# A change to a kernel

A Trainium2 kernel in Tile for eight cores. Each change is traced through the code before it is run; then its result is given, and at the end why.

## The inputs

From the reference program:

~~~python
kernel_name = 'mk_perceiver_d1_seqx_r4_216559'
~~~

The reference program's inputs, by name, type and shape, before any split over the cores:

~~~text
x: bfloat16 [1, 256, 512]
ctx_512: bfloat16 [1, 4096, 128]
L0_xattn_Wq: bfloat16 [2048, 512]
L0_xattn_w_kc_q: bfloat16 [16, 128, 384]
L0_xattn_w_kc_kv: bfloat16 [16, 128, 128]
L0_xattn_W_qr: bfloat16 [16, 384, 64]
L0_xattn_W_kr: bfloat16 [16, 128, 64]
L0_xattn_Wo: bfloat16 [512, 2048]
L0_attn_ln_w: bfloat16 [512]
L0_attn_ln_b: bfloat16 [512]
L0_attn_W_in: bfloat16 [512, 1536]
L0_attn_W_out: bfloat16 [512, 512]
L0_ffn_w1: bfloat16 [1408, 512]
L0_ffn_w2: bfloat16 [512, 1408]
L0_ffn_w3: bfloat16 [1408, 512]
~~~

## The kernel

This version passes the check below. Parts that the changes do not touch are left out, as marked.

~~~python
from contextlib import ExitStack
import numpy as np
import ml_dtypes
from concourse import mybir
import concourse.bass as bass
from concourse.mybir import AluOpType as A, ActivationFunctionType as AF, AxisListType as AX, EngineType as ET
BF = mybir.dt.bfloat16
F32 = mybir.dt.float32
G8 = [list(range(8))]
ALLAX = ("core_a", "core_b", "hbm")
MAGIC = 12582912.0
EPS = 1e-5
# ... lines 13 to 26 left out
def _tables():
# ... lines 28 to 31 left out
    tok = np.array([2 * p + qt for qt in range(2) for p in range(128)], dtype=np.float64)
# ... lines 33 to 49 left out
    C = np.ones((256, 2, 4, 32))
    C[..., :16] = np.cos(ang)[:, None, None, :]
    S = np.zeros((256, 2, 4, 16))
# ... lines 53 to 55 left out
    C[:, 0] *= sc
    S[:, 0] *= sc
    tab = np.concatenate([C.reshape(256, 256), S.reshape(256, 128)], axis=1)
    rtab = np.zeros((8, 128, 384), np.float32)
    for r in range(8):
        for g in range(4):
            rtab[r, 32 * g:32 * g + 32] = tab[32 * r:32 * r + 32]
    return qtab, kvtab, rtab.astype(np.float32)
def _consts():
    bf = ml_dtypes.bfloat16
    ident = np.eye(128, dtype=np.float32)
    sel = np.zeros((128, 2, 4, 32), np.float32)
    for r in range(8):
        for a in range(16):
            for qt in range(2):
                sel[16 * r + a, qt, :, 2 * a + qt] = 1.0
    i32 = np.tile(np.eye(32, dtype=np.float32), (4, 4))
    bones = np.kron(np.eye(4, dtype=np.float32), np.ones((32, 32), np.float32))
    return np.concatenate([ident, sel.reshape(128, 256), i32, bones], axis=1).astype(bf)
def kernel(tc, ins, outs):
    nc = tc.nc
    V, S, P, T = nc.vector, nc.scalar, nc.gpsimd, nc.tensor
# ... lines 78 to 81 left out
    d_rtab = nc.inline_tensor(rtab_h, name="rtab")
    d_cst = nc.inline_tensor(cst_h, name="cstb")
# ... lines 84 to 95 left out
    w1, w2, w3 = ins["L0_ffn_w1"], ins["L0_ffn_w2"], ins["L0_ffn_w3"]
    out = outs[0]
    def mm(o, l, r, start=True, stop=True):
        return T.matmul(o, lhsT=l, rhs=r, start=start, stop=stop)
    with ExitStack() as stack, tc.sbuf_pool(name="sb", bufs=1) as sb, tc.sbuf_pool(name="wk", bufs=1) as wk, tc.manual_schedule():
# ... lines 101 to 103 left out
        cst = sb.tile([128, 640], BF, name="cst")
        wqn = sb.tile([128, 2, 512], BF, name="wqn")
        wkr = sb.tile([128, 2, 64], BF, name="wkr")
        wkcq_t = sb.tile([128, 2, 384], BF, name="wkcq_t")
        qtab = sb.tile([128, 3, 2, 256], BF, name="qtab")
        wqr = sb.tile([128, 3, 2, 64], BF, name="wqr")
        wkv_t = sb.tile([128, 2, 128], BF, name="wkv_t")
        wo_t = sb.tile([128, 4, 256], BF, name="wo_t")
        xr4 = sb.tile([128, 512], BF, name="xr4")
        rtab = sb.tile([128, 384], F32, name="rtab")
# ... lines 114 to 121 stand in the diff
        pid = nc.sync.partition_id()
        S.dma_start(out=kv[:], in_=ctx[0].rearrange("(p j) d -> p j d", j=4))
        S.dma_start(out=cst[:, 0:128], in_=d_cst[:, 0:128])
        nc.sync.dma_start(out=kvt[:].rearrange("p s j d -> p s (j d)"), in_=d_kvtab[bass.ds(pid, 1), :, :].rearrange("o p (s f) -> p (o s) f", s=2))
        nc.sync.dma_start(out=wqn[:], in_=Wq.rearrange("(h k) d -> k h d", h=2))
        nc.sync.dma_start(out=wkr[:], in_=Wkr.rearrange("h d r -> d h r"))
        for h in range(2):
            nc.sync.dma_start(out=wqr[:, :, h, :], in_=Wqr[h].rearrange("(c p) r -> p c r", p=128))
        nc.sync.dma_start(out=wkcq_t[:], in_=wkcq.rearrange("h k q -> k h q"))
        nc.sync.dma_start(out=qtab[:], in_=d_qtab[:, :].rearrange("p (c s f) -> p c s f", c=3, s=2))
        ident = cst[:, 0:128]
# ... lines 133 to 152 stand in the diff
        KT = [sb.tile([128, 8, 256], BF, name=f"KT{i}") for i in range(2)]
        xc = sb.tile([128, 2, 512], BF, name="xc")
        hT = sb.tile([128, 4, 2, 128], BF, name="hT")
        wqT = sb.tile([128, 4, 2, 128], BF, name="wqT")
        qkT = sb.tile([128, 2, 256], BF, name="qkT")
        wqrT = sb.tile([128, 576], BF, name="wqrT")
        wkrT = sb.tile([128, 128], BF, name="wkrT")
        Wt = sb.tile([128, 2, 2, 3, 128], BF, name="Wt")
        RS = sb.tile([128, 256], F32, name="RS")
        D2 = sb.tile([128, 2, 128], F32, name="D2")
# ... lines 163 to 177 stand in the diff
        lwT = sb.tile([128, 8], F32, name="lwT")
        brep = sb.tile([128, 4, 32], BF, name="brep")
        xcL = sb.tile([128, 128], F32, name="xcL")
        xcN = sb.tile([32, 512], BF, name="xcN")
        mux = sb.tile([128, 2], F32, name="mux")
        ctxN = sb.tile([128, 4, 128], BF, name="ctxN")
        ctxT = sb.tile([128, 4, 128], BF, name="ctxT")
        rden = sb.tile([128, 2, 2], F32, name="rden")
        recv = sb.tile([128, 2, 514], BF, name="recv")
        wsr = sb.tile([128, 8, 4], F32, name="wsr")
        KTR = sb.tile([128, 8, 128], BF, name="KTR")
        VR = sb.tile([128, 8, 128], BF, name="VR")
        fr = sb.tile([32, 8, 512], BF, name="fr")
        cc = stack.enter_context(tc.collective(
            replica_groups=G8, sems=13,
            shared_outs=[KT[0][:], KT[1][:], KV[0][:], KV[1][:], wsr[:], Q1[:], Q3[:], recv[:], KTR[:], VR[:], Q2[:], fr[:]]))
# ... lines 194 to 198 left out
        px_ = stack.enter_context(tc.psum_pool(name="px", bufs=1))
        def X(shape, dt, nm):
            return px_.tile(shape, dt, name=nm, tag="X", bufs=2)
        def OA(shape, dt, nm):
            return px_.tile(shape, dt, name=nm, tag="OA", bufs=1)
        def OB(shape, dt, nm):
            return px_.tile(shape, dt, name=nm, tag="OB", bufs=1)
        def dummy(scr, n, cols=256):
            for _ in range(n):
                mm(scr[:, 0:cols], warm[:, 0:128], warm[:, 0:cols])
        with tc.psum_pool(name="ps", bufs=1) as ps:
            def SS(nm):
                return ps.tile([128, 2, 512], F32, name=nm, tag="S", bufs=2)
            def SB(nm):
                return ps.tile([128, 2, 1024], BF, name=nm, tag="S", bufs=2)
            scr = OA([128, 512], F32, "scr")
            dummy(scr, 8, 512)
# ... lines 216 to 219 left out
            jx = wk.tile([128, 512], BF, name="jx")
            vv = wk.tile([128, 2], F32, name="vv")
            rs = wk.tile([128, 2], F32, name="rs")
            S.copy(jx[:, 0:2], warm[:, 0:2])
            S.activation(jx[:], xt[:, 1, :], AF.Copy, accum_out=sx[:, 0:1])
            V.bn_stats(st[:], xt[:, 0, :])
            V.bn_aggr(mv[:], st[:])
            V.tensor_scalar(mu_1[:], sx[:, 0:1], 1.0 / 512.0, None, A.mult)
            V.tensor_scalar(xc[:, 0, :], xt[:, 0, :], mv[:, 0:1], None, A.subtract)
            V.tensor_scalar(xc[:, 1, :], xt[:, 1, :], mu_1[:], None, A.subtract)
            S.activation(jx[:], xc[:, 1, :], AF.Square, accum_out=sx[:, 1:2])
# ... lines 231 to 233 left out
            V.tensor_tensor(t1[:], kv[:], kvt[:, 0], A.mult)
            V.tensor_tensor(t2[:, :, 0:64], kv[:, :, 64:128], kvt[:, 1, :, 0:64], A.mult)
            V.tensor_tensor(t2[:, :, 64:128], kv[:, :, 0:64], kvt[:, 1, :, 64:128], A.mult)
            ph = [SB("ph"), SB("ph")]
            for i in range(2):
                for c in range(4):
                    T.transpose(ph[i][:, 0, c * 128:(c + 1) * 128], xc[:, i, c * 128:(c + 1) * 128], ident)
            S.copy(hT[:, :, 0, :], ph[0][:, 0, 0:512].rearrange("p (c k) -> p c k", c=4))
            V.tensor_copy(hT[:, :, 1, :], ph[1][:, 0, 0:512].rearrange("p (c k) -> p c k", c=4))
            V.tensor_tensor(kf, t1[:], t2[:], A.add)
            V.tensor_scalar(vv[:, 0:1], mv[:, 1:2], EPS, None, A.add)
            V.tensor_scalar(vv[:, 1:2], sx[:, 1:2], 1.0 / 512.0, EPS, A.mult, A.add)
            P.tensor_tensor(rs[:], vv[:], mhalf[:], A.pow)
            for i in range(2):
                P.tensor_scalar(D2[:, i, :], ident, rs[:, i:i + 1], None, A.mult)
            pw = [OB([128, 512], BF, "pw0"), X([128, 512], BF, "pw1")]
            for h in range(2):
                for c in range(4):
                    T.transpose(pw[h][:, c * 128:(c + 1) * 128], wqn[:, h, c * 128:(c + 1) * 128], ident)
            S.copy(wqT[:, :, 0, :], pw[0][:].rearrange("p (c k) -> p c k", c=4))
            V.tensor_copy(wqT[:, :, 1, :], pw[1][:].rearrange("p (c k) -> p c k", c=4))
            ptr = X([128, 512], BF, "ptr")
            for j in range(4):
                T.transpose(ptr[:, j * 128:(j + 1) * 128], kvr[:, j, 0:128], ident)
            S.copy(kvTa[:], ptr[:, 0:256])
            anchor = S.copy(kvTb[:], ptr[:, 256:512])
# ... lines 260 to 267 left out
            pr = X([128, 512], BF, "pr")
            for c in range(3):
                T.transpose(pr[:, c * 128:(c + 1) * 128], wqr[:, c].rearrange("p h r -> p (h r)"), ident)
            T.transpose(pr[:, 384:512], wkr[:].rearrange("p h r -> p (h r)"), ident)
# ... lines 272 to 275 left out
            for h in range(2):
                for c in range(4):
                    mm(pq[h][:, 0, 0:256], wqT[:, c, h, :], hT[:, c, :, :], start=(c == 0), stop=(c == 3))
            V.tensor_copy(qkT[:, 0, :], pq[0][:, 0, 0:256])
            S.copy(qkT[:, 1, :], pq[1][:, 0, 0:256])
            def wtil(v, tiles):
                for c in range(3):
                    for h in range(2):
                        mm(tiles[h][:, c * 128:(c + 1) * 128], wqrT[64 * h:64 * h + 64, 192 * v + 128 * c:192 * v + 128 * c + 128], wkrT[64 * h:64 * h + 64, :])
            qcs = []
            def qbig(c):
                pb = SS("pb")
                for h in range(2):
                    mm(pb[:, 0, h * 256:(h + 1) * 256], wkcq_t[:, h, c * 128:(c + 1) * 128], qkT[:, h, :])
                qb = wk.tile([128, 2, 256], BF, name="qb", bufs=3)
                S.copy(qb[:].rearrange("p h q -> p (h q)"), pb[:, 0, :])
                qc = wk.tile([128, 2, 2, 256], BF, name="qc", bufs=3)
                for v in range(2):
                    eng = P if (c, v) == (0, 1) else V
                    eng.tensor_tensor(qc[:, v], qb[:], qtab[:, c, v:v + 1, :].broadcast_to([128, 2, 256]), A.mult)
                qcs.append(qc)
            pwt = [OB([128, 384], F32, "pwt0"), X([128, 384], F32, "pwt1")]
# ... lines 298 to 300 left out
            dummy(scr, 1)
            qbig(0)
            prs = X([128, 256], F32, "prs")
            mm(prs[:], onef[:], D2[:].rearrange("p i f -> p (i f)"))
            qbig(1)
            S.copy(RS[:], prs[:])
            pwt = [OB([128, 384], F32, "pwt2"), X([128, 384], F32, "pwt3")]
            wtil(1, pwt)
            qbig(2)
            for h in range(2):
                S.copy(Wt[:, h, 1].rearrange("p c d -> p (c d)"), pwt[h][:])
            dummy(scr, 5)
            pqt = [X([128, 256], F32, "pqt0"), OB([128, 256], F32, "pqt1")]
            order = [(0, 0), (1, 0), (1, 1), (2, 0), (2, 1), (0, 1)]
            for c, v in order:
                for h in range(2):
                    mm(pqt[h][:], Wt[:, h, v, c, :], qcs[c][:, v, h, :], start=(c == 0 and v == 0), stop=(c == 0 and v == 1))
            for h in range(2):
                V.tensor_tensor(qT[:, h, :], pqt[h][:], RS[:], A.mult)
            def later(out_, in_):
# ... lines 321 to 341 stand in the diff
                s_ = SS("s_")
                for l in range(2):
                    mm(s_[:, l, :], KT[t][:, r, l * 128:(l + 1) * 128], qT[:].rearrange("p h q -> p (h q)"))
                pp = wk.tile([128, 2, 512], BF, name="pp", bufs=4)
                S.activation(pp[:], s_[:], AF.Exp)
                return pp
            def av(g, pp):
                t, r = g // 8, g % 8
                for l in range(2):
                    for k in range(4):
                        mm(po[k // 2][:, k % 2, 0:129], pp[:, l, k * 128:(k + 1) * 128],
                           KV[t][:, r, l * 130:l * 130 + 129], start=(g == 0 and l == 0 and k % 2 == 0), stop=(g == 15 and l == 1 and k % 2 == 1))
# ... lines 354 to 361 stand in the diff
            def wsum_b():
                wsum = late["ws"]
                pwx = X([128, 3], F32, "pwx")
                mm(pwx[:], onef[:], wsum[:])
# ... lines 366 to 411 stand in the diff
                n = 128 * ns
                ka = wk.tile([128, 256], F32, name="ka", bufs=2)
                kb = wk.tile([128, 8, 8, 2], F32, name="kb", bufs=2)
                s0 = src[:, o:o + n]
                sv = s0.rearrange("p (s i w) -> p s i w", s=4 * ns, w=2)
                tv = rtab[:, 256 + c0 // 2:256 + c0 // 2 + n // 2].rearrange("p (s i w) -> p s i w", s=4 * ns, w=2)
                V.tensor_tensor(ka[:, 0:n], s0, rtab[:, c0:c0 + n], A.mult)
                V.tensor_tensor(kb[:, 0:4 * ns, :, 0], sv[:, :, 0:8, 1], tv[:, :, :, 0], A.mult)
                V.tensor_tensor(kb[:, 0:4 * ns, :, 1], sv[:, :, 0:8, 0], tv[:, :, :, 1], A.mult)
                kav = ka[:, 0:n].rearrange("p (s f) -> p s f", s=4 * ns)
                if rr is None:
                    dv = dst.rearrange("p (s f) -> p s f", s=4 * ns)
                    V.tensor_tensor(dv[:, :, 0:16], kav[:, :, 0:16], kb[:, 0:4 * ns].rearrange("p s i w -> p s (i w)"), A.add)
                    V.tensor_copy(dv[:, :, 16:32], kav[:, :, 16:32])
                else:
                    V.tensor_tensor(kav[:, :, 0:16], kav[:, :, 0:16], kb[:, 0:4 * ns].rearrange("p s i w -> p s (i w)"), A.add)
                    V.scalar_tensor_tensor(dst, ka[:, 0:n], rr, bias, A.mult, A.add)
            def win_a():
                pl = X([128, 8], BF, "pl")
                T.transpose(pl[:], lr[:], ident[0:8, 0:8])
                V.tensor_copy(lwT[:], pl[:])
                V.tensor_copy(brep[:], lwT[:, 4:8].unsqueeze(2).broadcast_to([128, 4, 32]))
            def win_b():
                pbw = X([128, 384], F32, "pbw")
                for b in range(4):
                    for g in range(4):
                        mm(pbw[32 * g:32 * g + 32, :], brep[:, b, :],
# ... lines 439 to 446 stand in the diff
                V.bn_stats(st2[:], xr4[:])
                V.bn_aggr(mux[:], st2[:])
                for c in range(4):
                    sl = slice(32 * c, 32 * c + 32)
                    V.tensor_scalar(xcL[sl, :], xr4[sl, c * 128:(c + 1) * 128], mux[sl, 0:1], None, A.subtract)
# ... lines 452 to 458 stand in the diff
                V.tensor_scalar(nmw[:], sm[:], 1.0 / 512.0, None, A.mult)
                V.tensor_copy(wom[:], nmw[:])
                for b in range(4):
                    V.tensor_scalar(wop[:, b, :], wout[:, b, :], nmw[:, b:b + 1], None, A.subtract)
            def wsum_r():
# ... lines 464 to 474 stand in the diff
                    pps.append(scores(g + 2))
                av(g, pps[g])
                for f in sides.get(g, []):
                    f()
# ... lines 479 to 503 stand in the diff
            for j in range(4):
                T.transpose(px[:, j * 128:(j + 1) * 128], qo[:, j * 176:j * 176 + 128], ident)
            for j in range(4):
                T.transpose(px2[:, j * 128:(j + 1) * 128], qo[:, j * 176 + 128:j * 176 + 176], ident)
            S.copy(sA[:], px[:])
            S.copy(sB[:], px2[:])
        with tc.psum_pool(name="pt", bufs=1, reuse_waits="tile") as pt:
            def B(tag, shape, dt, nm):
                return pt.tile(shape, dt, name=nm, tag=tag, bufs=1)
# ... lines 513 to 533 stand in the diff
            v2 = wk.tile([128, 2], F32, name="v2")
            rr = sb.tile([128, 2], F32, name="rr")
# ... lines 536 to 542 stand in the diff
                for b in range(4):
                    for g in range(4):
                        mm(dst[32 * g:32 * g + 32, :], YT[:, b, :],
                           wp[:, b, s * 512 + g * 128:s * 512 + g * 128 + 128], start=(b == 0), stop=(b == 3))
            kf2 = wk.tile([128, 128], BF, name="kf2")
            rope(pK, 128, kf2[:], 1, rr[:, 0:1], bwr[:, 128:256], 0)
# ... lines 549 to 561 stand in the diff
            wait(9, VR[:])
            wait(5, Q1[:])
            wait(6, Q3[:])
            wait(10, Q2[:, 0:8, :])
            wait(11, Q2[:, 8:11, :])
            xrc = sb.tile([128, 128], F32, name="xrc")
            xrh = sb.tile([128, 128], BF, name="xrh")
            xrl = sb.tile([128, 128], BF, name="xrl")
# ... lines 570 to 600 stand in the diff
                    T.transpose(pP[hh % 2][:, hh // 2, i, :], Pn[:, hh, i * 128:(i + 1) * 128], ident)
                if hh % 2 == 0:
                    V.tensor_copy(PTs[:, hh], pP[0][:, hh // 2])
                else:
                    S.copy(PTs[:, hh], pP[1][:, hh // 2])
            rd = wk.tile([128, 4], F32, name="rd")
            V.reciprocal(rd[:], den[:])
            Dq = wk.tile([128, 4, 32], BF, name="Dq")
            V.tensor_tensor(Dq[:], i32x4[:, 0:32].unsqueeze(1).broadcast_to([128, 4, 32]), rd[:].unsqueeze(2).broadcast_to([128, 4, 32]), A.mult)
            pC = B("C", [128, 128], F32, "pC")
            pRD = LT("pRD")
            mm(pRD[:, 0:128], bones, Dq[:].rearrange("p h q -> p (h q)"))
            RDs = wk.tile([128, 128], F32, name="RDs")
            V.tensor_copy(RDs[:], pRD[:, 0:128])
            for hh in range(4):
                for i in range(2):
                    for g in range(4):
                        mm(pC[32 * g:32 * g + 32, 32 * hh:32 * hh + 32], VR[:, 2 * g + i, 32 * hh:32 * hh + 32], PTs[:, hh, i, 32 * g:32 * g + 32], start=(i == 0), stop=(i == 1))
            c2T = wk.tile([128, 4, 32], BF, name="c2T")
            V.tensor_tensor(c2T[:].rearrange("p h q -> p (h q)"), pC[:], RDs[:], A.mult)
# ... lines 621 to 642 stand in the diff
            V.tensor_scalar(tq[:], x2c[:], rc[:], 127.0, A.mult, A.mult)
            xq = wk.tile([128, 128], BF, name="xq")
# ... lines 645 to 664 stand in the diff
            V.tensor_scalar(hsa[:], sab[:, 0:1], 0.5, None, A.mult)
            kk = wk.tile([128, 1], F32, name="kk")
            V.tensor_tensor(kk[:], hsa[:], sab[:, 1:2], A.mult)
# ... lines 668 to 709 stand in the diff
            fo = sb.tile([128, 128], BF, name="fo")
            V.scalar_tensor_tensor(fo[:], pO[:, 0:128], sh[:], x2f[:], A.mult, A.add)
            send(12, fr[:].rearrange("t r (c f) -> t r c f", c=4), fo[:], repeat="R (c t) f -> S t R c f", sizes={"c": 4})
            wait(12, fr[:])
            nc.sync.dma_start(out=out[0].rearrange("(r t) f -> t r f", r=8), in_=fr[:])
~~~

## The check

Each version is built for the chip and then run in the instruction-level simulator with its race detector on. The run must end, and the outputs must be finite and agree with the reference within bounds. A version can fail by a data race, a semaphore race, a deadlock, NaN or inf, wrong values, a read of memory that it has not written, or a refusal by the build. The simulator fills memory that was never written with NaN and refuses most reads of bytes that still belong to an earlier tile. Tile gives a tile its slot at its first write; tiles of one tag take their slots in the order in which the code first writes them, while other ready work may be reordered; a deadlock over slots is found when the kernel is built. The race detector takes semaphore waits and drains, with what follows from them, as order. Queue order serves between TensorE's matmuls and transposes, except in the row-tile case below; on another engine it does not order a compute instruction's write after an earlier compute instruction's read, whatever the distance. It also counts as data races, when nothing orders them, two engines on one PSUM bank and 32-partition quadrant, reads included; two matmuls from different row tiles of one tiling mode into one bank and quadrant; and two Pool instructions in which different Q7 cores both read or both write the same 16 partitions, the cores being counted from each operand's start partition. A wait on an engine's compute instruction covers its earlier compute instructions. Most reads of SBUF or PSUM bytes last written under another tensor's name are refused, padding included.

## Change 1, to the kernel above

~~~diff
--- before.py
+++ after.py
@@ -114,8 +114,8 @@
         win = sb.tile([128, 4, 1536], BF, name="win")
         wout = sb.tile([128, 4, 512], BF, name="wout")
         lr = sb.tile([8, 128], BF, name="lr")
-        w1n = sb.tile([88, 2, 512], BF, name="w1n")
-        w3n = sb.tile([88, 2, 512], BF, name="w3n")
+        w1n = sb.tile([128, 6, 128], BF, name="w1n")
+        w3n = sb.tile([128, 6, 128], BF, name="w3n")
         w2n = sb.tile([128, 4, 176], BF, name="w2n")
         late = {}
         nc.sync.dma_start(out=xt[:], in_=x[0].rearrange("(p i) d -> p i d", i=2))
@@ -133,20 +133,27 @@
         sel4 = cst[:, 128:384].rearrange("p (q c t) -> p q (c t)", q=2, c=4)
         i32x4 = cst[:, 384:512]
         bones = cst[:, 512:640]
+        c512 = sb.tile([128, 1], BF, name="c512")
+        V.memset(c512[:], 1.0 / 512.0)
+        wmf = sb.tile([128, 2], F32, name="wmf")
+        wmb = sb.tile([128, 2], BF, name="wmb")
         warm = sb.tile([128, 512], BF, name="warm")
         V.memset(warm[:], 0.0)
         onef = sb.tile([128, 128], F32, name="onef")
         V.memset(onef[:], 1.0)
         mhalf = sb.tile([128, 2], F32, name="mhalf")
         V.memset(mhalf[:], -0.5)
+        magc = sb.tile([128, 1], F32, name="magc")
+        V.memset(magc[:], MAGIC)
         wst = sb.tile([128, 4], F32, name="wst")
         V.memset(wst[:], 0.0)
         kvr = sb.tile([128, 4, 130], BF, name="kvr")
         V.memset(kvr[:, :, 128:130], 1.0)
         par = sb.tile([128, 2, 514], BF, name="par")
         V.memset(par[:, :, 513:514], 0.0)
-        qbd = sb.tile([128, 4, 4, 32], BF, name="qbd")
-        P.memset(qbd[:], 0.0)
+        P.memset(w1n[:, 5, :], 0.0)
+        P.memset(w3n[:, 5, :], 0.0)
+        P4 = sb.tile([128, 128], F32, name="P4")
         kvTa = sb.tile([128, 256], BF, name="kvTa")
         kvTb = sb.tile([128, 256], BF, name="kvTb")
         KV = [sb.tile([128, 8, 260], BF, name=f"KV{i}") for i in range(2)]
@@ -163,15 +170,15 @@
         qT = sb.tile([128, 2, 256], BF, name="qT")
         M = sb.tile([128, 2, 512], BF, name="M")
         Mm = sb.tile([128, 2], BF, name="Mm")
-        Q1 = sb.tile([128, 8, 4, 176], BF, name="Q1")
-        Q3 = sb.tile([128, 8, 4, 176], BF, name="Q3")
+        Q1 = sb.tile([128, 8, 4, 192], BF, name="Q1")
+        Q3 = sb.tile([128, 8, 4, 192], BF, name="Q3")
         Q2 = sb.tile([128, 11, 512], BF, name="Q2")
-        sn1 = sb.tile([128, 704], BF, name="sn1")
-        sn3 = sb.tile([128, 704], BF, name="sn3")
+        sn1 = sb.tile([128, 768], BF, name="sn1")
+        sn3 = sb.tile([128, 768], BF, name="sn3")
         sA = sb.tile([128, 512], BF, name="sA")
         sB = sb.tile([48, 512], BF, name="sB")
         swb = sb.tile([128, 3], F32, name="swb")
-        wp = win
+        wp = sb.tile([128, 4, 1536], BF, name="wp")
         wop = sb.tile([128, 4, 512], BF, name="wop")
         wom = sb.tile([128, 4], BF, name="wom")
         bwr = sb.tile([128, 384], F32, name="bwr")
@@ -321,21 +328,23 @@
                 i = nc.sync.dma_start(out=out_, in_=in_)
                 tc.add_manual_dep(i.ins, anchor.ins.name, SYNC, reason="after kv")
                 return i
-            later(w1n[:], w1.rearrange("(i p) d -> p i d", p=88))
-            later(w3n[:], w3.rearrange("(i p) d -> p i d", p=88))
+            for wn, w in ((w1n, w1), (w3n, w3)):
+                for c in range(4):
+                    later(wn[32 * c:32 * c + 32, 0:5, :], w[0:160, c * 128:(c + 1) * 128].rearrange("(k h) f -> h k f", h=32))
+                    later(wn[32 * c:32 * c + 16, 5, :], w[160:176, c * 128:(c + 1) * 128])
             later(w2n[:], w2.rearrange("(j p) c -> p j c", p=128))
+            for c in range(4):
+                later(xr4[32 * c:32 * c + 32, :], x[0, bass.ds(pid * 32, 32), :])
             later(wo_t[:], Wo.rearrange("(j p) c -> p j c", p=128))
             later(wkv_t[:], wkckv.rearrange("h k d -> k h d"))
             later(lr[0:4, :].rearrange("q (c f) -> q c f", c=4), lnw.rearrange("(c q f) -> q c f", c=4, q=4))
             later(lr[4:8, :].rearrange("q (c f) -> q c f", c=4), lnb.rearrange("(c q f) -> q c f", c=4, q=4))
-            later(cst[:, 128:640], d_cst[:, 128:640])
-            later(rtab[:], d_rtab[bass.ds(pid, 1), :, :].rearrange("o p f -> (o p) f"))
-            for c in range(4):
-                later(xr4[32 * c:32 * c + 32, :], x[0, bass.ds(pid * 32, 32), :])
             for g in range(4):
                 later(wout[32 * g:32 * g + 32], Wout[128 * g:128 * g + 128, :].rearrange("(hh dh) f -> dh hh f", dh=32))
+            later(cst[:, 128:640], d_cst[:, 128:640])
             for c in range(4):
                 later(win[32 * c:32 * c + 32], Win[128 * c:128 * c + 128, :].rearrange("(b f) n -> f b n", b=4))
+            later(rtab[:], d_rtab[bass.ds(pid, 1), :, :].rearrange("o p f -> (o p) f"))
             po = [OA([128, 2, 256], F32, "poA"), OB([128, 2, 256], F32, "poB")]
             def scores(g):
                 t, r = g // 8, g % 8
@@ -354,8 +363,8 @@
             thp = wk.tile([128, 3], F32, name="thp")
             thn = wk.tile([128, 3], F32, name="thn")
             def wsum_a():
-                V.tensor_reduce(wst[0:88, 0:1], w1n[:].rearrange("p i d -> p (i d)"), AX.X, A.add, apply_absolute_value=True)
-                V.tensor_reduce(wst[0:88, 1:2], w3n[:].rearrange("p i d -> p (i d)"), AX.X, A.add, apply_absolute_value=True)
+                V.tensor_reduce(wst[:, 0:1], w1n[:].rearrange("p i d -> p (i d)"), AX.X, A.add, apply_absolute_value=True)
+                V.tensor_reduce(wst[:, 1:2], w3n[:].rearrange("p i d -> p (i d)"), AX.X, A.add, apply_absolute_value=True)
                 V.tensor_reduce(wst[:, 2:3], w2n[:].rearrange("p j c -> p (j c)"), AX.X, A.add, apply_absolute_value=True)
                 send(4, wsr[:], wst[:], repeat="R p f -> S p R f")
                 wait(4, wsr[:])
@@ -366,46 +375,44 @@
                 V.tensor_scalar(swb[:], pwx[:], 1.0 / (1408.0 * 512.0), EPS, A.mult, A.max)
                 V.tensor_scalar(thp[:], swb[:], 0.5, None, A.mult)
                 V.tensor_scalar(thn[:], swb[:], -0.5, None, A.mult)
+            def M_m():
+                pwm = X([128, 2], F32, "pwm")
+                for h in range(2):
+                    for j in range(4):
+                        mm(pwm[:, h:h + 1], wo_t[:, j, h * 128:(h + 1) * 128], c512[:], start=(j == 0), stop=(j == 3))
+                V.tensor_copy(wmf[:], pwm[:])
+                V.tensor_copy(wmb[:], wmf[:])
             def M_a(h):
                 pw_ = X([128, 512], BF, "pw_")
                 for j in range(4):
                     T.transpose(pw_[:, j * 128:(j + 1) * 128], wo_t[:, j, h * 128:(h + 1) * 128], ident)
                 woT = wk.tile([128, 512], BF, name="woT", bufs=2)
-                V.tensor_copy(woT[:], pw_[:])
+                V.tensor_scalar(woT[:], pw_[:], wmf[:, h:h + 1], None, A.subtract)
                 late["woT", h] = woT
             def M_b(h):
                 pm = X([128, 512], F32, "pm")
                 mm(pm[:], wkv_t[:, h, :], late["woT", h][:])
-                mf = wk.tile([128, 512], F32, name="mf")
-                ms_ = wk.tile([128, 2], F32, name="ms_", bufs=2)
-                S.activation(mf[:], pm[:], AF.Copy, accum_out=ms_[:, 0:1])
-                V.tensor_scalar(ms_[:, 1:2], ms_[:, 0:1], 1.0 / 512.0, None, A.mult)
-                V.tensor_copy(Mm[:, h:h + 1], ms_[:, 1:2])
-                V.tensor_scalar(M[:, h, :], mf[:], ms_[:, 1:2], None, A.subtract)
-            def quant(wn, k, np_, perm):
+                if h:
+                    V.tensor_copy(M[:, h, :], pm[:])
+                else:
+                    S.copy(M[:, h, :], pm[:])
+            def M_c():
+                pmm = X([128, 2], F32, "pmm")
+                for h in range(2):
+                    mm(pmm[:, h:h + 1], wkv_t[:, h, :], wmb[:, h:h + 1])
+                V.tensor_copy(Mm[:], pmm[:])
+            def quant(wn, k):
                 n = wn.shape[1] * wn.shape[2]
                 wf = wn[:].rearrange("p i d -> p (i d)")
-                qa = wk.tile([128, 1024], BF, name="qa", bufs=1)
-                qb2 = wk.tile([128, 1024], BF, name="qb2", bufs=1)
-                V.tensor_scalar(qa[0:np_, 0:n], wf, thp[0:np_, k:k + 1], None, A.is_gt)
-                V.tensor_scalar(qb2[0:np_, 0:n], wf, thn[0:np_, k:k + 1], None, A.is_lt)
-                qo = wk.tile([128, 1024], BF, name="qo", bufs=2)
-                if perm:
-                    for i in range(2):
-                        q_, a_, b_ = (t[0:np_, i * 512:(i + 1) * 512] for t in (qo, qa, qb2))
-                        V.tensor_tensor(q_.rearrange("p (b c f) -> p c b f", c=4, b=4), a_.rearrange("p (c b f) -> p c b f", c=4, b=4),
-                                        b_.rearrange("p (c b f) -> p c b f", c=4, b=4), A.subtract)
-                else:
-                    V.tensor_tensor(qo[0:np_, 0:n], qa[0:np_, 0:n], qb2[0:np_, 0:n], A.subtract)
+                qa = wk.tile([128, 768], BF, name="qa", bufs=1)
+                qb2 = wk.tile([128, 768], BF, name="qb2", bufs=1)
+                V.tensor_scalar(qa[:, 0:n], wf, thp[:, k:k + 1], None, A.is_gt)
+                V.tensor_scalar(qb2[:, 0:n], wf, thn[:, k:k + 1], None, A.is_lt)
+                qo = wk.tile([128, 768], BF, name="qo", bufs=2)
+                V.tensor_tensor(qo[:, 0:n], qa[:, 0:n], qb2[:, 0:n], A.subtract)
                 late["qo", k] = qo
             def q13(k, sn, Qd, sem):
-                qo = late["qo", k]
-                px = X([128, 4, 176], BF, "px")
-                for i in range(2):
-                    for b in range(4):
-                        T.transpose(px[:, b, 88 * i:88 * i + 88],
-                                    qo[0:88, i * 512 + b * 128:i * 512 + (b + 1) * 128], ident[0:88, 0:88])
-                V.tensor_copy(sn[:], px[:].rearrange("p c f -> p (c f)"))
+                V.transpose(sn[:].rearrange("p (b k t) -> p k b t", b=4, k=6), late["qo", k][:].rearrange("p (k b f) -> p k b f", k=6, b=4))
                 send(sem, Qd[:].rearrange("p r b f -> p r (b f)"), sn[:], repeat="R p f -> S p R f")
             def rope(src, c0, dst, ns, rr=None, bias=None, o=None):
                 o = c0 if o is None else o
@@ -439,8 +446,10 @@
                            win[:, b, :].rearrange("p (s g f) -> p s g f", s=3, g=4)[:, :, g, :], start=(b == 0), stop=(b == 3))
                 rope(pbw, 0, bwr[:, 0:256], 2)
                 V.tensor_copy(bwr[:, 256:384], pbw[:, 256:384])
-            def win_c():
-                for b in range(4):
+            def win_c(b):
+                if b == 3:
+                    S.activation(wp[:, b, :], win[:, b, :], AF.Copy, scale=lwT[:, b:b + 1])
+                else:
                     V.tensor_scalar(wp[:, b, :], win[:, b, :], lwT[:, b:b + 1], None, A.mult)
             def side_x():
                 st2 = wk.tile([128, 6], F32, name="st2")
@@ -452,7 +461,7 @@
                 V.tensor_scalar(xcN[:], xr4[0:32, :], mux[0:32, 0:1], None, A.subtract)
             def side_wout():
                 sm = wk.tile([128, 4], F32, name="sm_")
-                jk = wk.tile([128, 512], BF, name="jk")
+                jk = jx
                 for b in range(4):
                     V.tensor_scalar(jk[:], wout[:, b, :], 0.0, 0.0, A.add, A.add, accum_out=sm[:, b:b + 1])
                 nmw = wk.tile([128, 4], F32, name="nmw")
@@ -464,11 +473,11 @@
                 wsum = wk.tile([128, 3], F32, name="wsum")
                 V.tensor_reduce(wsum[:], wsr[:, :, 0:3].rearrange("p r f -> p f r"), AX.X, A.add)
                 late["ws"] = wsum
-            sides = {2: [wsum_a, side_x], 4: [lambda: M_a(0), lambda: M_a(1), wsum_r], 5: [lambda: M_b(0), lambda: M_b(1)],
-                     7: [wsum_b, lambda: quant(w1n, 0, 88, True)], 8: [win_a],
-                     10: [lambda: q13(0, sn1, Q1, 5), lambda: quant(w3n, 1, 88, True)],
-                     11: [side_wout], 13: [lambda: q13(1, sn3, Q3, 6)],
-                     14: [win_b], 15: [win_c]}
+            sides = {2: [wsum_a, side_x, lambda: P.tensor_copy(P4[:], i32x4)], 4: [M_m], 5: [lambda: M_a(0), lambda: M_a(1), wsum_r],
+                     6: [wsum_b, lambda: quant(w1n, 0), lambda: q13(0, sn1, Q1, 5)],
+                     8: [lambda: M_b(0), lambda: M_b(1), M_c, lambda: quant(w3n, 1), lambda: q13(1, sn3, Q3, 6)],
+                     10: [win_a], 11: [side_wout],
+                     13: [lambda: win_c(0), lambda: win_c(1), lambda: win_c(2)]}
             pps = [scores(0), scores(1)]
             for g in range(16):
                 if g + 2 < 16:
@@ -479,25 +488,29 @@
             for h in range(2):
                 V.reciprocal(rden[:, h, :], po[h][:, :, 128])
             for qt in range(2):
-                S.activation(ctxN[:, qt, :], po[0][:, qt, 0:128], AF.Copy, scale=rden[:, 0, qt:qt + 1])
-                V.tensor_scalar(ctxN[:, 2 + qt, :], po[1][:, qt, 0:128], rden[:, 1, qt:qt + 1], None, A.mult)
-            pct = X([128, 512], BF, "pct")
-            for k in (0, 2, 1, 3):
-                T.transpose(pct[:, k * 128:(k + 1) * 128], ctxN[:, k, :], ident)
-            V.tensor_copy(ctxT[:].rearrange("p k d -> p (k d)"), pct[:])
+                S.activation(ctxN[:, 2 * qt, :], po[0][:, qt, 0:128], AF.Copy, scale=rden[:, 0, qt:qt + 1])
+                V.tensor_scalar(ctxN[:, 2 * qt + 1, :], po[1][:, qt, 0:128], rden[:, 1, qt:qt + 1], None, A.mult)
+            pct = [X([128, 256], BF, "pct0"), X([128, 256], BF, "pct1")]
+            for qt in range(2):
+                for h in range(2):
+                    T.transpose(pct[qt][:, h * 128:(h + 1) * 128], ctxN[:, 2 * qt + h, :], ident)
+            V.tensor_copy(ctxT[:, 0:2, :].rearrange("p k d -> p (k d)"), pct[0][:])
+            S.copy(ctxT[:, 2:4, :].rearrange("p k d -> p (k d)"), pct[1][:])
             pM = [SS("pM0"), SS("pM1")]
             pmn = X([128, 2], F32, "pmn")
             for qt in range(2):
                 for h in range(2):
-                    mm(pM[qt][:, 0, :], ctxT[:, 2 * h + qt, :], M[:, h, :], start=(h == 0), stop=(h == 1))
+                    mm(pM[qt][:, 0, :], ctxT[:, 2 * qt + h, :], M[:, h, :], start=(h == 0), stop=(h == 1))
                 for h in range(2):
-                    mm(pmn[:, qt:qt + 1], ctxT[:, 2 * h + qt, :], Mm[:, h:h + 1], start=(h == 0), stop=(h == 1))
-            S.copy(par[:, 0, 0:512], pM[0][:, 0, :])
-            V.tensor_copy(par[:, 1, 0:512], pM[1][:, 0, :])
+                    mm(pmn[:, qt:qt + 1], ctxT[:, 2 * qt + h, :], Mm[:, h:h + 1], start=(h == 0), stop=(h == 1))
+            V.tensor_copy(par[:, 0, 0:512], pM[0][:, 0, :])
+            S.copy(par[:, 1, 0:512], pM[1][:, 0, :])
             V.tensor_copy(par[:, :, 512], pmn[:])
             send(7, recv[:], par[:], rearrange="R (S a) q f -> S (R a) q f")
             wait(7, recv[:])
-            quant(w2n, 2, 128, False)
+            win_c(3)
+            win_b()
+            quant(w2n, 2)
             qo = late["qo", 2]
             px = OB([128, 512], BF, "pxa")
             px2 = X([48, 512], BF, "pxb")
@@ -513,21 +526,22 @@
             def LT(nm):
                 return X([128, 130], F32, nm)
             scr = B("D", [128, 512], F32, "scr2")
-            dummy(scr, 14)
             L1 = LT("L1")
             R1 = OA([128, 512], F32, "R1")
+            for qt in range(2):
+                mm(L1[:, 128:129], sel4[:, qt, :], recv[:, qt, 512:513], start=(qt == 0), stop=(qt == 1))
             for c in range(4):
                 for qt in range(2):
                     mm(L1[32 * c:32 * c + 32, 0:128], sel4[:, qt, 0:32], recv[:, qt, c * 128:(c + 1) * 128], start=(qt == 0), stop=(qt == 1))
             for qt in range(2):
                 mm(R1[:], sel4[:, qt, :], recv[:, qt, 0:512], start=(qt == 0), stop=False)
             mm(R1[:], i32x4[0:32, :], xcN[:], start=False, stop=True)
-            for qt in range(2):
-                mm(L1[:, 128:129], sel4[:, qt, :], recv[:, qt, 512:513], start=(qt == 0), stop=(qt == 1))
             Yb = wk.tile([128, 128], BF, name="Yb")
             V.tensor_tensor(Yb[:], L1[:, 0:128], xcL[:], A.add)
             YT = wk.tile([128, 4, 32], BF, name="YT")
             V.transpose(YT[:].rearrange("p b t -> p (b t)"), Yb[:])
+            L1s = wk.tile([128, 130], F32, name="L1s")
+            S.copy(L1s[:, 0:129], L1[:, 0:129])
             jq = wk.tile([128, 512], BF, name="jq")
             ss1 = wk.tile([128, 1], F32, name="ss1")
             S.activation(jq[:], R1[:], AF.Square, accum_out=ss1[:])
@@ -536,7 +550,6 @@
             V.tensor_scalar(v2[:, 0:1], ss1[:], (1.0 + EPS) / 512.0, EPS * EPS, A.mult, A.add)
             V.tensor_scalar(v2[:, 1:2], ss1[:], 1.0 / 512.0, EPS, A.mult, A.add)
             P.tensor_tensor(rr[:], v2[:], mhalf[:], A.pow)
-            dummy(scr, 3)
             pK = OB([128, 128], F32, "pK")
             pVQ = B("A", [128, 2, 128], F32, "pVQ")
             for s, dst in ((1, pK[:]), (2, pVQ[:, 1, :]), (0, pVQ[:, 0, :])):
@@ -549,13 +562,15 @@
             KTs = sb.tile([128, 128], BF, name="KTs")
             V.transpose(KTs[:], kf2[:])
             Vs = sb.tile([128, 128], BF, name="Vs")
-            V.scalar_tensor_tensor(Vs[:], pVQ[:, 1, :], rr[:, 0:1], bwr[:, 256:384], A.mult, A.add)
+            Vf = wk.tile([128, 128], F32, name="Vf")
+            S.activation(Vf[:], pVQ[:, 1, :], AF.Copy, scale=rr[:, 0:1])
+            P.tensor_tensor(Vs[:], Vf[:], bwr[:, 256:384], A.add)
             send(8, KTR[:], KTs[:], repeat="R p f -> S p R f")
             send(9, VR[:], Vs[:], repeat="R (u a) f -> S (R a) u f", sizes={"a": 16})
             qf = wk.tile([128, 128], BF, name="qf")
             rope(pVQ[:, 0, :], 0, qf[:], 1, rr[:, 0:1], bwr[:, 0:128], 0)
-            for g in range(4):
-                V.transpose(qbd[32 * g:32 * g + 32, :, g, :], qf[32 * g:32 * g + 32, :].rearrange("p (h t) -> p h t", h=4))
+            qTs = wk.tile([128, 128], BF, name="qTs")
+            V.transpose(qTs[:], qf[:])
             send(10, Q2[:, 0:8, :], sA[:], repeat="R (u a) f -> S (R a) u f", sizes={"a": 16})
             send(11, Q2[:, 8:11, :], sB[:], repeat="R (u a) f -> S (R a) u f", sizes={"a": 16})
             wait(8, KTR[:])
@@ -570,31 +585,31 @@
             rx1 = wk.tile([128, 1], F32, name="rx1")
             x1c = wk.tile([128, 128], F32, name="x1c")
             mu1 = wk.tile([128, 1], F32, name="mu1")
-            V.tensor_tensor(x1c[:], L1[:, 0:128], xcL[:], A.add)
-            V.tensor_tensor(mu1[:], L1[:, 128:129], mux[:, 0:1], A.add)
+            P.tensor_tensor(x1c[:], L1s[:, 0:128], xcL[:], A.add)
+            P.tensor_tensor(mu1[:], L1s[:, 128:129], mux[:, 0:1], A.add)
             P.tensor_scalar(rx1[:], rr[:, 1:2], 1.0, None, A.add)
             P.tensor_scalar(xrc[:], x1c[:], rx1[:], None, A.mult)
             P.tensor_copy(xrh[:], xrc[:])
             P.tensor_tensor(xrl[:], xrc[:], xrh[:], A.subtract)
-            dummy(scr, 14)
+            dummy(scr, 4)
+            R2 = [B("A", [128, 256], F32, "R2a"), B("D", [128, 256], F32, "R2b")]
+            for c in range(4):
+                for lh in range(2):
+                    for ch in range(4):
+                        mm(R2[c // 2][32 * ch:32 * ch + 32, (c % 2) * 128:(c % 2) * 128 + 128], ident[:, 32 * c:32 * c + 32], (xrh, xrl)[lh][:],
+                           start=(c % 2 == 0 and lh == 0), stop=False)
             nm = wk.tile([128, 4], F32, name="nm")
             den = wk.tile([128, 4], F32, name="den")
             Pn = wk.tile([128, 4, 256], BF, name="Pn")
             pS = [B("B", [128, 256], F32, "pS0"), B("C", [128, 256], F32, "pS1"), OB([128, 256], F32, "pS2"), OA([128, 256], F32, "pS3")]
             for hh in range(4):
-                mm(pS[hh][:].rearrange("p (r t) -> p r t", r=8), qbd[:, hh, :, :].rearrange("p g t -> p (g t)"),
-                   KTR[:, :, 32 * hh:32 * hh + 32])
+                for g in range(4):
+                    sl = slice(32 * g, 32 * g + 32)
+                    mm(pS[hh][sl, :].rearrange("p (r t) -> p r t", r=8), qTs[sl, 32 * hh:32 * hh + 32], KTR[sl, :, 32 * hh:32 * hh + 32])
             for hh in range(4):
                 V.tensor_reduce(nm[:, hh:hh + 1], pS[hh][:], AX.X, A.max, negate=True)
                 S.activation(Pn[:, hh, :].rearrange("p (i r a) -> p r i a", i=2, r=8), pS[hh][:].rearrange("p (r i a) -> p r i a", r=8, i=2), AF.Exp, bias=nm[:, hh:hh + 1], accum_out=den[:, hh:hh + 1])
             PTs = wk.tile([128, 4, 2, 128], BF, name="PTs")
-            dummy(scr, 6)
-            R2 = B("A", [128, 512], F32, "R2")
-            for c in range(4):
-                for ch in range(4):
-                    mm(R2[32 * ch:32 * ch + 32, c * 128:(c + 1) * 128], ident[:, 32 * c:32 * c + 32], xrh[:], start=(c == 0), stop=False)
-                for ch in range(4):
-                    mm(R2[32 * ch:32 * ch + 32, c * 128:(c + 1) * 128], ident[:, 32 * c:32 * c + 32], xrl[:], start=False, stop=False)
             pP = [X([128, 2, 2, 128], BF, "pP0"), B("B", [128, 2, 2, 128], BF, "pP1")]
             for hh in range(4):
                 for i in range(2):
@@ -621,22 +636,25 @@
             L2 = LT("L2")
             for hh in range(4):
                 for c in range(4):
-                    mm(R2[32 * c:32 * c + 32, :], c2T[:, hh, :], wop[:, hh, :], start=False, stop=(hh == 3))
+                    mm(L2[32 * c:32 * c + 32, 128:129], c2T[:, hh, :], wom[:, hh:hh + 1], start=(hh == 0), stop=(hh == 3))
             for hh in range(4):
                 for c in range(4):
                     mm(L2[32 * c:32 * c + 32, 0:128], c2T[:, hh, :], wop[:, hh, c * 128:(c + 1) * 128], start=(hh == 0), stop=(hh == 3))
-            for hh in range(4):
-                for c in range(4):
-                    mm(L2[32 * c:32 * c + 32, 128:129], c2T[:, hh, :], wom[:, hh:hh + 1], start=(hh == 0), stop=(hh == 3))
-            amx = wk.tile([128, 1], F32, name="amx")
-            V.tensor_reduce(amx[:], R2[:], AX.X, A.max, apply_absolute_value=True)
-            jq2 = wk.tile([128, 512], BF, name="jq2")
-            ss2 = wk.tile([128, 1], F32, name="ss2")
-            S.activation(jq2[:], R2[:], AF.Square, accum_out=ss2[:])
+            for w in range(2):
+                for hh in range(4):
+                    for c in range(4):
+                        mm(R2[w][32 * c:32 * c + 32, :], c2T[:, hh, :], wop[:, hh, w * 256:(w + 1) * 256], start=False, stop=(hh == 3))
             x2c = wk.tile([128, 128], F32, name="x2c")
             V.tensor_tensor(x2c[:], L2[:, 0:128], xrc[:], A.add)
+            amx = wk.tile([128, 2], F32, name="amx")
+            ss2 = wk.tile([128, 2], F32, name="ss2")
+            jq2 = wk.tile([128, 512], BF, name="jq2")
+            for w in range(2):
+                V.tensor_reduce(amx[:, w:w + 1], R2[w][:], AX.X, A.max, apply_absolute_value=True)
+            for w in range(2):
+                S.activation(jq2[:, w * 256:(w + 1) * 256], R2[w][:], AF.Square, accum_out=ss2[:, w:w + 1])
             am_ = wk.tile([128, 1], F32, name="am_")
-            V.tensor_scalar(am_[:], amx[:], EPS * EPS ** 0.5, None, A.max)
+            V.tensor_scalar(am_[:], amx[:, 0:1], amx[:, 1:2], EPS * EPS ** 0.5, A.max, A.max)
             rc = wk.tile([128, 1], F32, name="rc")
             V.reciprocal(rc[:], am_[:])
             tq = wk.tile([128, 128], F32, name="tq")
@@ -645,20 +663,24 @@
             V.tensor_scalar(xq[:], tq[:], MAGIC, MAGIC, A.add, A.subtract)
             xqT = wk.tile([128, 4, 32], BF, name="xqT")
             V.transpose(xqT[:].rearrange("p b t -> p (b t)"), xq[:])
-            dummy(scr, 8)
+            vs2 = wk.tile([128, 1], F32, name="vs2")
+            V.tensor_scalar(vs2[:], ss2[:, 0:1], ss2[:, 1:2], 1.0 / 512.0, A.add, A.mult)
+            vs3 = wk.tile([128, 1], F32, name="vs3")
+            V.tensor_scalar(vs3[:], vs2[:], EPS, None, A.add)
+            rs2 = wk.tile([128, 1], F32, name="rs2")
+            P.tensor_tensor(rs2[:], vs3[:], mhalf[:, 0:1], A.pow)
+            scr = OA([128, 512], F32, "scr3")
+            dummy(scr, 6)
             pB = OB([128, 352], F32, "pB")
-            pA = OA([128, 352], F32, "pA")
-            for pz, Qz in ((pB, Q3), (pA, Q1)):
+            pA = [OA([128, 192], F32, "pA0"), B("B", [128, 160], F32, "pA1")]
+            UU = ((0, 6), (6, 11))
+            for pz, Qz, u0, u1 in ((pB, Q3, 0, 11), (pA[0], Q1, 0, 6), (pA[1], Q1, 6, 11)):
                 for b in range(4):
                     for g in range(4):
-                        mm(pz[32 * g:32 * g + 32, :].rearrange("p (u s a) -> p u s a", u=11, s=2), xqT[:, b, :],
-                           Qz[:, 2 * g:2 * g + 2, b, :].rearrange("p s (u a) -> p u s a", a=16), start=(b == 0), stop=(b == 3))
-            vs2 = wk.tile([128, 1], F32, name="vs2")
-            V.tensor_scalar(vs2[:], ss2[:], 1.0 / 512.0, EPS, A.mult, A.add)
-            rs2 = wk.tile([128, 1], F32, name="rs2")
-            P.tensor_tensor(rs2[:], vs2[:], mhalf[:, 0:1], A.pow)
+                        mm(pz[32 * g:32 * g + 32, :].rearrange("p (u s a) -> p u s a", u=u1 - u0, s=2), xqT[:, b, :],
+                           Qz[:, 2 * g:2 * g + 2, b, 16 * u0:16 * u1].rearrange("p s (u a) -> p u s a", a=16), start=(b == 0), stop=(b == 3))
             am1 = wk.tile([128, 1], F32, name="am1")
-            V.tensor_scalar(am1[:], amx[:], rs2[:], EPS, A.mult, A.max)
+            V.tensor_scalar(am1[:], am_[:], rs2[:], EPS, A.mult, A.max)
             sab = wk.tile([128, 2], F32, name="sab")
             V.tensor_scalar(sab[:], swb[:, 0:2], am1[:], 1.0 / 127.0, A.mult, A.mult)
             hsa = wk.tile([128, 1], F32, name="hsa")
@@ -668,42 +690,45 @@
             mu2 = wk.tile([128, 1], F32, name="mu2")
             V.tensor_tensor(mu2[:], mu1[:], L2[:, 128:129], A.add)
             x2f = wk.tile([128, 128], F32, name="x2f")
-            V.tensor_scalar(x2f[:], x2c[:], mu2[:], None, A.add)
+            P.tensor_scalar(x2f[:], x2c[:], mu2[:], None, A.add)
             pBs = wk.tile([128, 352], F32, name="pBs")
             S.copy(pBs[:], pB[:])
             th = wk.tile([128, 352], F32, name="th")
-            S.activation(th[:], pA[:], AF.Tanh, scale=hsa[:])
             ab = wk.tile([128, 352], F32, name="ab")
-            V.tensor_tensor(ab[:], pA[:], pBs[:], A.mult)
             ub = wk.tile([128, 352], F32, name="ub")
-            V.scalar_tensor_tensor(ub[:], th[:], 1.0, ab[:], A.add, A.mult)
-            ah = wk.tile([128, 1], F32, name="ah")
-            V.tensor_reduce(ah[:], ub[:], AX.X, A.max, apply_absolute_value=True)
-            m4 = wk.tile([32, 4], F32, name="m4")
-            for g in range(4):
-                V.tensor_copy(m4[:, g:g + 1], ah[32 * g:32 * g + 32, :])
-            mx = wk.tile([32, 1], F32, name="mx")
-            V.tensor_reduce(mx[:], m4[:], AX.X, A.max)
-            km = wk.tile([32, 1], F32, name="km")
-            V.tensor_scalar(km[:], mx[:], kk[0:32, :], EPS, A.mult, A.max)
-            rk = wk.tile([32, 1], F32, name="rk")
+            ah = wk.tile([128, 2], F32, name="ah")
+            for w, (u0, u1) in enumerate(UU):
+                sl = slice(32 * u0, 32 * u1)
+                S.activation(th[:, sl], pA[w][:], AF.Tanh, scale=hsa[:])
+                V.tensor_tensor(ab[:, sl], pA[w][:], pBs[:, sl], A.mult)
+                V.scalar_tensor_tensor(ub[:, sl], th[:, sl], 1.0, ab[:, sl], A.add, A.mult)
+                V.tensor_reduce(ah[:, w:w + 1], ub[:, sl], AX.X, A.max, apply_absolute_value=True)
+            ah4 = wk.tile([128, 2, 4], F32, name="ah4")
+            V.tensor_tensor(ah4[:], ah[:].unsqueeze(2).broadcast_to([128, 2, 4]),
+                            bones.rearrange("p (g t) -> p g t", g=4)[:, :, 0].unsqueeze(1).broadcast_to([128, 2, 4]), A.mult)
+            pmx = B("C", [128, 8], F32, "pmx")
+            mm(pmx[:], P4[:], ah4[:].rearrange("p w g -> p (w g)"))
+            mx = wk.tile([128, 1], F32, name="mx")
+            V.tensor_reduce(mx[:], pmx[:], AX.X, A.max)
+            km = wk.tile([128, 1], F32, name="km")
+            V.tensor_scalar(km[:], mx[:], kk[:], EPS, A.mult, A.max)
+            rk = wk.tile([128, 1], F32, name="rk")
             V.reciprocal(rk[:], km[:])
             s2 = wk.tile([128, 1], F32, name="s2")
-            for g in range(4):
-                V.tensor_scalar(s2[32 * g:32 * g + 32, :], rk[:], kk[0:32, :], 127.0, A.mult, A.mult)
+            V.tensor_scalar(s2[:], rk[:], kk[:], 127.0, A.mult, A.mult)
             hqT = wk.tile([128, 11, 32], BF, name="hqT")
             sh = wk.tile([128, 1], F32, name="sh")
-            for g in range(4):
-                P.tensor_scalar(sh[32 * g:32 * g + 32, :], km[:], swb[0:32, 2:3], 1.0 / 127.0, A.mult, A.mult)
+            P.tensor_scalar(sh[:], km[:], swb[:, 2:3], 1.0 / 127.0, A.mult, A.mult)
             pO = LT("pO")
-            dummy(scr, 24)
-            for u0, u1 in ((0, 6), (6, 11)):
-                n = (u1 - u0) * 32
-                tq2 = wk.tile([128, 192], F32, name="tq2", bufs=2)
-                hq = wk.tile([128, 192], BF, name="hq", bufs=2)
-                V.tensor_scalar(tq2[:, 0:n], ub[:, u0 * 32:u1 * 32], s2[:], MAGIC, A.mult, A.add)
-                V.tensor_scalar(hq[:, 0:n], tq2[:, 0:n], MAGIC, None, A.subtract)
-                V.transpose(hqT[:, u0:u1, :].rearrange("p u t -> p (u t)"), hq[:, 0:n])
+            dummy(scr, 10)
+            tq2 = th
+            hq = wk.tile([128, 352], BF, name="hq")
+            V.tensor_scalar(tq2[:, 0:192], ub[:, 0:192], s2[:], MAGIC, A.mult, A.add)
+            S.activation(tq2[:, 192:352], ub[:, 192:352], AF.Identity, bias=magc[:], scale=s2[:])
+            for u0, u1 in UU:
+                sl = slice(32 * u0, 32 * u1)
+                V.tensor_scalar(hq[:, sl], tq2[:, sl], MAGIC, None, A.subtract)
+                V.transpose(hqT[:, u0:u1, :].rearrange("p u t -> p (u t)"), hq[:, sl])
                 for u in range(u0, u1):
                     for c in range(4):
                         mm(pO[32 * c:32 * c + 32, 0:128], hqT[:, u, :], Q2[:, u, c * 128:(c + 1) * 128], start=(u == 0), stop=(u == 10))
~~~

### Trace

1. The diff, in order.
   - `w1n`, `w3n` become [128,6,128].
   - `c512`, `wmf`, `wmb`, `magc`, `P4` are new; `qbd` goes; slab 5 is zeroed on Pool.
   - `Q1`, `Q3` go from 176 to 192 columns, `sn1`, `sn3` from 704 to 768; `wp` becomes its own tile.
   - The `later` DMAs are relaid.
   - `M_m`, `M_a`, `M_b`, `M_c` centre Wo before the product; `q13` uses a Vector transpose.
   - `win_c` is split, `jk = jx`, `sides` is rescheduled, and `ctxN`, `ctxT` are reindexed with two `pct` tiles.
   - `win_c(3)` and `win_b` follow wait 7.
   - L1's mean column moves first and `L1s` is copied out; `Vs` goes through Scalar and Pool; `qTs` replaces `qbd`.
   - `R2` becomes two tiles, tags A and D. `pS` uses row tiles.
   - L2 is reordered; `amx` and `ss2` get two columns.
   - `scr3` takes tag OA; `pA` is split over OA and B; the group maximum goes through `P4` and `pmx`; `dummy(scr, 10)` precedes the output loop.

2. Are the weights covered? `wn[32*c:32*c+32, 0:5, :]` takes rows 0 to 159, and `wn[32*c:32*c+16, 5, :]` rows 160 to 175. Partitions 32c+16 to 32c+31 of slab 5 keep the zeros from `P.memset(w1n[:, 5, :], 0.0)`. The full-height `tensor_reduce` therefore meets only written bytes, and the zeros add nothing to the sum.

3. Does the Vector transpose give the old layout? For c=0, k=0, b=0, `qo[h, 0, 0, f]` goes to `sn[f, 0, 0, h]`. For c=3, k=5, b=3, row 160+h lands at partition 96+f, column 3·192+160+h. The readers use `16 * u0:16 * u1`, which ends at 176, so the pad is sent but not multiplied. The send moves 768 columns into 4·192. Shapes agree.

4. Is M the same? `pwm` averages 512 rows with 1/512, exact in bf16, and `woT` subtracts that per-partition mean. `Mm` is `wkv` times `wmb`. The two column groups of `pwm` run one after the other, so the second `start` clears bits only after the first column is complete. The algebra holds to bf16 rounding.

5. Context: `ctxN[:, 2*qt+h]` is transposed into `pct[qt]` and read as `ctxT[:, 2 * qt + h, :]`. All four indices match. `win_c(0..2)` follow `win_a` at 10; `win_b` reads unscaled `win`, which `wp` no longer overwrites.

6. L1: `L1[:, 128:129]` finishes both `qt` matmuls before the quadrant `start` writes. A `start` clears bits and not data, as the Trainium skill's PSUM page states, so column 128 survives. L2 puts its mean column first in the same way. Pool reads `L1s` in SBUF, columns 0 to 128, all written by `S.copy`; no Pool operand is in PSUM.

7. Do the row tiles of `pS` collide? For g=0 rows 0–31 write quadrant 0; for g=3 rows 96–127 write quadrant 3. Each bank and quadrant sees a single row tile, and the four `hh` use four banks. `qTs[32g+f, 32hh+t]` is exactly the nonzero block of the old `qbd`.

8. R2: at c=0, lh=0 each quadrant gets `start`; c=1 finds clear bits and overwrites columns 128–255; lh=1 then adds. R2b opens the same way at c=2. Tag D was `scr2`, whose last use is `dummy(scr, 4)`, before R2b's first write. Tag A's `pVQ` has been read by then.

9. Now the other scratch. `scr = OA([128, 512], F32, "scr3")` is written by `dummy(scr, 6)`. OA is `bufs=1`. Next comes `pA = [OA([128, 192], F32, "pA0"), ...]`, first written by the second trip of the `pz` loop. `scr` is not rebound after that, and below stands `dummy(scr, 10)`, before the output loop. The slot sequence on OA is therefore pS3, scr3, pA0, with scr3 still to be written ten times after pA0's first write.

10. Can pA0 get the slot? A tile's release depends on all its accessors, so scr3 is freed only after the ten later matmuls. In code order pA0's matmul comes first on TensorE and waits for that release, while the dummies stand behind it: a cycle. Is there an escape? The dummies read only `warm` and are ready work, so a scheduler that lifts them ahead of pA0 would free the slot. The kernel runs under `tc.manual_schedule()`, and these dummies are placed at chosen spots, which points to kept order. What `manual_schedule` permits is not printed, so this stays likely rather than certain. The former code kept `scr` on D, away from pA.

11. The rest of the tail. `ah4` masks `ah` by `bones` column 32g, and `P4` sums the partitions congruent mod 32, so `pmx` holds each group's maximum on all 128 partitions. `mx`, `km`, `rk`, `s2` and `sh` are full height, which removes the shifted Pool writes. `tq2 = th` is overwritten after `ub` was formed, a dependency Tile tracks. `AF.Identity` takes per-partition scale and bias, both legal on ScalarE.

12. Space: `wp` adds 12288 bytes and Q1 with Q3 2048; `mf`, `jk`, `qbd`, `tq2` and smaller scratch give back several KiB. Some tiles are left out, so no total can be formed.

13. Weighing: layouts, banks and sums close. What remains is OA's single slot, asked for by pA0 while scr3 has writes to come. If code order is kept on TensorE, the build should report a slot deadlock before any simulation; if the dummies are lifted, the version should pass, with step 7's row tiles its riskiest access, closed by `pS[hh][sl, :]`. The forecast is a deadlock.

Verdict before the run: it deadlocks (chance of passing: 42 in 100).

### Result

The version deadlocked.

~~~text
concourse.bass_interp.DeadlockException: Deadlock detected!
Tile pA0_1136 (needed by I-1154, InstMatmult from kernel.py::99) is waiting for a slot of tag 'OA' of pool 'px' (bufs=1); all of that tag's slots are held by scr3_1128.
If the tiles on a line above must be live at the same time, raise bufs= for their tag or give some of them another tag.
Core 0, ins I-1155, InstMatmult from kernel.py::99 deadlocked waiting for instruction I-1154, InstMatmult from kernel.py::99 to start in instruction I-1155
Core 0, ins I-1156, InstMatmult from kernel.py::99 deadlocked waiting for instruction I-1154, InstMatmult from kernel.py::99 to start in instruction I-1156
Core 0, ins I-1158, InstMatmult from kernel.py::99 deadlocked waiting for instruction I-1156, InstMatmult from concourse/kernels/
~~~

## Trying a fix

Steps 9 and 10 found it: pA0_1136, needed by I-1154, waits for tag 'OA' (bufs=1), held by scr3_1128, whose accessors include `dummy(scr, 10)` below. The scratch needs a bank nobody claims later; D is idle after R2b's reads, whereas B and C next serve pA1 and pmx.

~~~diff
--- before.py
+++ after.py
@@ -670,5 +670,5 @@
             rs2 = wk.tile([128, 1], F32, name="rs2")
             P.tensor_tensor(rs2[:], vs3[:], mhalf[:, 0:1], A.pow)
-            scr = OA([128, 512], F32, "scr3")
+            scr = B("D", [128, 512], F32, "scr3")
             dummy(scr, 6)
             pB = OB([128, 352], F32, "pB")
~~~

Tag D then runs scr2, R2b, scr3, with nothing after it, so no tile waits for the late dummies. OA runs pS3, pA0. The first six dummies now wait for R2b's maximum and square reads, neither of which needs anything behind them on TensorE. PSUM still has eight banks. The main risk is a fault that the deadlock hid, such as SBUF space or the row tiles of `pS`; the printed code gives neither strong support. Chance of passing: 77 in 100.

The patched version passed the check.

The run confirms that moving scr3 to tag D cures the fault for the check; the patched version was not run on a chip. All 16 dummies stay. The first six now wait for R2b's maximum and Square reads, where on OA they waited for pS3's Exp. Tag A, idle after R2a's reads, is another place. Changed lines elsewhere passed together and were not tested singly.

## Why change 1 failed

The deciding rule comes from the message: a tile that needs a slot waits while an earlier tile of a one-slot tag is still to be used. A scratch tile lives until its own last use, so a matmul that reads nothing of value still holds the bank. Before the change `scr2` stayed on D, where R2 and both tiles of the `pz` loop made no claim, and its late dummies held up no other tile.

On a chip. The build stops while the instructions are being ordered, so no program exists and nothing reaches a chip.

The trace in hindsight. The forecast was right, and for the right cause: steps 9 and 10 decided it.

Step 10 left open, by a guess about `tc.manual_schedule()`, whether the dummies might be lifted ahead. The result settles that for this build: they were not. Step 12 rested on tiles left out, so its space was open too. The patched version keeps every other changed line and passes, so the space fits, and the check found no fault in the parts that steps 2 to 8 and 11 closed. No second fault showed.

To carry over. When a scratch PSUM tile is moved to another tag, follow its Python name to the last use before the name is bound to another tile: with `bufs=1` and TensorE's code order kept by `tc.manual_schedule()`, no other tile of that tag may be first written on TensorE between its first write and that use, even if the later uses are only warm-up matmuls.
